# A change to a kernel

A Trainium2 kernel in raw Bass. Each change is traced through the code before it is run; then its result is given, and at the end why.

## The inputs

From the reference program:

~~~python
kernel_name = 'mk_cond_resid_d2_seqx_r4_6943b0'
_drawn_inputs = setup_inputs
def setup_inputs(seed: int=0):
    np.random.seed(seed)
    _w = jnp.asarray
    def _rec_inputs():
        import jax
        import jax.numpy as jnp
        _rk = jax.random.key(seed)
        x = -7.109e-05 + 0.9999 * jax.random.normal(jax.random.fold_in(_rk, 1), (128, 64, 1024), jnp.float32)
        _lenS = 64 - jax.random.randint(jax.random.fold_in(_rk, 7), (128,), 0, max(1, 64 // 4) + 1, jnp.int32)
        _lenS2 = 64 - jax.random.randint(jax.random.fold_in(_rk, 8), (128,), 0, max(1, 64 // 4) + 1, jnp.int32)
        itok_B_0_15 = jax.random.randint(jax.random.fold_in(_rk, 11), (128,), 0, 16, jnp.int32)
        itok_B_4_50 = jax.random.randint(jax.random.fold_in(_rk, 12), (128,), 4, 51, jnp.int32)
        return (x, itok_B_0_15, itok_B_4_50)
    x, itok_B_0_15, itok_B_4_50 = _rec_inputs()
    def _L0_cond_setup():
        import jax, jax.numpy as jnp
        import numpy as np
        NUM_CONDITIONS = 16
        IN_CH = 64
        OUT_CH = 64
        B = 64
        T = 1024
        key = jax.random.key(seed)
        k_x, k_w, k_c = jax.random.split(key, 3)
        x = jax.random.normal(k_x, (B, IN_CH, T), dtype=jnp.float32)
        bound = float(np.sqrt(6.0 / IN_CH))
        weights = jax.random.uniform(k_w, (NUM_CONDITIONS, IN_CH, OUT_CH), dtype=jnp.float32, minval=-bound, maxval=bound)
        condition = jax.random.randint(k_c, (B,), 0, NUM_CONDITIONS, dtype=jnp.int64)
        return {'x': x, 'weights': weights, 'condition': condition}
    _L0_cond_all = _L0_cond_setup()
    _L0_cond_in = {k: v for k, v in _L0_cond_all.items() if k in ('weights',)}
    del _L0_cond_all
    def _L1_cond_setup():
        import jax, jax.numpy as jnp
        import numpy as np
        RANK = 16
        ALPHA = 16.0
        SCALING = ALPHA / RANK
        key = jax.random.key(seed)
        k1, k2, k3, k4 = jax.random.split(key, 4)
        batch, n_tok, d_in, d_out, n_adapters, rank = (8, 512, 1024, 1024, 64, RANK)
        x = jax.random.normal(k1, (batch, n_tok, d_in), dtype=jnp.float32)
        A = jax.random.normal(k2, (n_adapters, d_out, rank), dtype=jnp.float32) * 0.02
        B = jax.random.normal(k3, (n_adapters, rank, d_in), dtype=jnp.float32)
        adapter_ids = jax.random.randint(k4, (batch,), 0, n_adapters, dtype=jnp.int32)
        return {'x': x, 'A': A, 'B': B, 'adapter_ids': adapter_ids}
    _L1_cond_all = _L1_cond_setup()
    _L1_cond_in = {k: v for k, v in _L1_cond_all.items() if k in ('A', 'B')}
    del _L1_cond_all
    return {'x': x, 'itok_B_0_15': itok_B_0_15, 'itok_B_4_50': itok_B_4_50, 'L0_cond_weights': _L0_cond_in['weights'], 'L1_cond_A': _L1_cond_in['A'], 'L1_cond_B': _L1_cond_in['B']}
def setup_inputs(seed=0):
    import zlib
    import numpy as np
    out = dict(_drawn_inputs(seed))
    spreads = {}
    factors = {}
    for name, (base, spread) in spreads.items():
        noise = np.random.default_rng([zlib.crc32(name.encode()), seed]).standard_normal(out[name].shape)
        drawn = base * np.exp(spread * noise) if base else spread * noise
        out[name] = jnp.asarray(drawn.astype(out[name].dtype))
    for name, factor in factors.items():
        out[name] = (out[name] * factor).astype(out[name].dtype)
    return out
~~~

## The kernel

This version passes the check below.

~~~python
from contextlib import ExitStack
import concourse.bass as bass
from concourse import mybir
F32 = mybir.dt.float32
I32 = mybir.dt.int32
ALU = mybir.AluOpType
AX_X = mybir.AxisListType.X
P = 128
A_AFTER_B = ((0,), (1, 2), (3, 4, 5), (6,))
UNROLL = 4
A_RAWS = 4
M_AT, B_AT, A_AT = range(3)
BUSY_BEFORE_B = (18, 4, 8, 18)
BUSY_BEFORE_PAIR = (8, 8, 4)
def wait(engine, semaphore, value):
    if not isinstance(value, int) or value > 0:
        engine.wait_ge(semaphore, value)
def cond_lora_kernel(nc, x, cond_ids, adapter_ids, cond_w, lora_a, lora_b, out):
    BATCH, C, T = x.shape
    CONDS = cond_w.shape[0]
    ADAPTERS, _, R = lora_a.shape
    PAIRS = BATCH // 2
    CHUNKS = T // P
    BANK = 512
    HALVES = T // BANK
    PER_SLAB = C // R
    SLABS = ADAPTERS // PER_SLAB
    PER_GROUP = P // R
    GROUPS = ADAPTERS // PER_GROUP
    QUADS = 4
    assert 2 * C == P and 2 * R * QUADS == P and CHUNKS == 2 * QUADS and HALVES == 2
    assert PAIRS % UNROLL == 0 and CONDS * C == T
    a_loads = lora_a.rearrange("(g e q) (w s) r -> g (q w) e (s r)", q=QUADS, e=2, s=32)
    b_loads = lora_b.rearrange("(l g a) r t -> l (a r) g t", g=2, a=PER_GROUP)
    x_pairs = x.rearrange("(n a) c t -> n a c t", a=2)
    out_pairs = out.rearrange("(n a) c t -> n (a c) t", a=2)
    with ExitStack() as ctx:
        def sb(name, shape, dtype=F32):
            return ctx.enter_context(nc.sbuf_tensor(name, shape, dtype))
        def sem(name):
            return ctx.enter_context(nc.semaphore(name))
        at_table = sb("at_table", [P, SLABS, T])
        bt_table = sb("bt_table", [P, CHUNKS, ADAPTERS, R])
        m_table = sb("m_table", [P, CONDS, C])
        ident = sb("ident", [P, P])
        ident4 = sb("ident4", [P, 2 * R])
        ident2 = sb("ident2", [P, C])
        ids = sb("ids", [1, 2, BATCH], I32)
        offsets = sb("offsets", [1, 3, BATCH], I32)
        cond_row = sb("cond_row", [1, BATCH], I32)
        group_row = sb("group_row", [1, BATCH], I32)
        slab_row = sb("slab_row", [1, BATCH], I32)
        ids_all = sb("ids_all", [P, BATCH], I32)
        in_slab = sb("in_slab", [P, BATCH], I32)
        slab_mask = sb("slab_mask", [P, PAIRS, PER_SLAB])
        a_raw = sb("a_raw", [P, A_RAWS, 2, 32 * R])
        b_raw = sb("b_raw", [P, 2, 2, T])
        moving = sb("moving", [P, UNROLL, 2, T])
        weights = sb("weights", [P, UNROLL, 2, C])
        b_pair = sb("b_pair", [P, UNROLL, CHUNKS, 2, R])
        x_t = sb("x_t", [P, 2, CHUNKS, P])
        result = sb("result", [P, UNROLL, T])
        bx_parts = sb("bx_parts", [P, P])
        bx_spread = sb("bx_spread", [P, PER_SLAB, R])
        bank = [ctx.enter_context(nc.psum_tensor(f"bank{k}", [P, BANK], F32)) for k in range(8)]
        out_bank = bank[0:4]
        xt_bank = bank[4:6]
        parts_bank = bank[6]
        spread_bank = bank[7]
        bx_cols = spread_bank[:, 0:R]
        h_cols = spread_bank[:, P : P + C]
        ids_in = sem("ids_in")
        ids_all_in = sem("ids_all_in")
        w_in = sem("w_in")
        clamped = sem("clamped")
        offsets_ready = sem("offsets_ready")
        mask_steps = sem("mask_steps")
        ident_steps = sem("ident_steps")
        ident_ready = sem("ident_ready")
        ident2_ready = sem("ident2_ready")
        ident4_ready = sem("ident4_ready")
        m_table_ready = sem("m_table_ready")
        a_raw_in = [sem(f"a_raw_in{k}") for k in range(A_RAWS)]
        b_raw_in = [sem(f"b_raw_in{k}") for k in range(2)]
        b_turned = sem("b_turned")
        b_moved = sem("b_moved")
        a_turned = sem("a_turned")
        a_lower = sem("a_lower")
        a_upper = sem("a_upper")
        x_in = [sem(f"x_in{k}") for k in range(UNROLL)]
        stored = [sem(f"stored{k}") for k in range(UNROLL)]
        last_stored = sem("last_stored")
        xt_done = sem("xt_done")
        xt_moved = sem("xt_moved")
        b_staged = sem("b_staged")
        m_staged = sem("m_staged")
        slab_staged = sem("slab_staged")
        parts_done = sem("parts_done")
        parts_moved = sem("parts_moved")
        bx_done = sem("bx_done")
        spread_ready = sem("spread_ready")
        h_done = sem("h_done")
        h_moved = sem("h_moved")
        out_done = sem("out_done")
        out_moved = sem("out_moved")
        block = ctx.enter_context(nc.Block())
        def pairs(engine, step, first=0, last=0):
            turns = PAIRS // UNROLL
            for turn in range(first):
                for slot in range(UNROLL):
                    step(turn * UNROLL + slot, slot, turn)
            with engine.Fori(first, turns - last) as turn:
                for slot in range(UNROLL):
                    step(turn * UNROLL + slot, slot, turn)
            for turn in range(turns - last, turns):
                for slot in range(UNROLL):
                    step(turn * UNROLL + slot, slot, turn)
        def place(engine, kind, batch, last):
            return nc.values_load(
                offsets[:, kind, bass.ds(batch, 1)], engines=[engine], min_val=0, max_val=last,
                skip_runtime_bounds_check_because="the ids are clamped before the places are worked out",
            )
        @block.sync
        def _(sp):
            def load_b(n):
                k = n % 2
                wait(sp, b_turned, (n - 1) * 4)
                sp.dma_start(b_raw[:, k, :, :], b_loads[n]).then_inc(b_raw_in[k], 16)
            def load_a(g):
                k = g % A_RAWS
                wait(sp, a_turned, g - A_RAWS + 1)
                sp.dma_start(a_raw[:, k, :, :], a_loads[g]).then_inc(a_raw_in[k], 16)
            def load_x(pair, slot, turn):
                wait(sp, out_done, (pair - UNROLL + 1) * HALVES)
                sp.dma_start(moving[0:C, slot, 0, :], x_pairs[pair, 0]).then_inc(x_in[slot], 16)
                sp.dma_start(moving[C:P, slot, 1, :], x_pairs[pair, 1]).then_inc(x_in[slot], 16)
            def store(pair, slot, turn):
                sp.wait_ge(out_moved, (pair + 1) * HALVES)
                sp.dma_start(out_pairs[pair], result[:, slot, :]).then_inc(stored[slot], 16)
            for n, groups in enumerate(A_AFTER_B):
                load_b(n)
                for g in groups:
                    load_a(g)
            load_x(0, 0, 0)
            load_a(GROUPS - 1)
            for slot in range(1, UNROLL):
                load_x(slot, slot, 0)
            with sp.Fori(1, PAIRS // UNROLL) as turn:
                for slot in range(UNROLL):
                    load_x(turn * UNROLL + slot, slot, turn)
                    store((turn - 1) * UNROLL + slot, slot, turn)
            for slot in range(UNROLL - 1):
                store(PAIRS - UNROLL + slot, slot, 0)
            for half in range(HALVES):
                sp.wait_ge(out_moved, (PAIRS - 1) * HALVES + half + 1)
                cols = slice(half * BANK, (half + 1) * BANK)
                sp.dma_start(out_pairs[PAIRS - 1][:, cols], result[:, UNROLL - 1, cols]).then_inc(last_stored, 16)
            for slot in range(UNROLL):
                sp.wait_ge(stored[slot], 16 * (PAIRS // UNROLL - (slot == UNROLL - 1)))
            sp.wait_ge(last_stored, 16 * HALVES)
        @block.gpsimd
        def _(pool):
            nc.gpsimd.memset(ident[:, :], 0.0).then_inc(ident_steps, 1)
            pool.wait_ge(ident_steps, 1)
            nc.gpsimd.affine_select(
                out=ident[:, :], in_=ident[:, :], compare_op=ALU.not_equal, fill=1.0, base=0,
                pattern=[[-1, P]], channel_multiplier=1,
            ).then_inc(ident_ready, 1)
            pool.wait_ge(ident2_ready, 1)
            pool.wait_ge(w_in, 16)
            for n, rows in enumerate((slice(C, P), slice(0, C))):
                wait(pool, m_table_ready, n)
                nc.gpsimd.tensor_tensor(
                    m_table[rows, :, :], m_table[0:C, :, :],
                    ident2[0:C, :].unsqueeze(1).to_broadcast([C, CONDS, C]), ALU.add,
                ).then_inc(m_table_ready, 1)
            pool.wait_ge(offsets_ready, 3)
            def stage(pair, slot, turn):
                at = [place(mybir.EngineType.Pool, B_AT, 2 * pair + h, (ADAPTERS - 1) * R) for h in range(2)]
                if isinstance(pair, int) and pair == 0:
                    pool.wait_ge(b_moved, 2 * GROUPS)
                wait(pool, parts_done, pair - UNROLL + 1)
                for h in range(2):
                    nc.gpsimd.tensor_copy(
                        b_pair[:, slot, :, h, :],
                        bt_table[:, :, :, :].rearrange("p j a r -> p j (a r)")[:, :, bass.ds(at[h], R)],
                    ).then_inc(b_staged, 1)
            pairs(pool, stage, first=1)
        @block.scalar
        def _(act):
            act.dma_start(ids[:, 0, :], cond_ids.rearrange("(o n) -> o n", o=1)).then_inc(ids_in, 16)
            act.dma_start(ids[:, 1, :], adapter_ids.rearrange("(o n) -> o n", o=1)).then_inc(ids_in, 16)
            act.dma_start(ids_all[:, :], adapter_ids.partition_broadcast(P)).then_inc(ids_all_in, 16)
            act.dma_start(m_table[0:C, :, :], cond_w.rearrange("w c d -> c w d")).then_inc(w_in, 16)
            def copy_upper(g):
                act.wait_ge(a_turned, g + 1)
                nc.scalar.copy(at_table[C:P, 2 * g + 1, :], at_table[0:C, 2 * g, :]).then_inc(a_upper, 1)
            def move_b(g, u):
                act.wait_ge(b_turned, 2 * g + u + 1)
                nc.scalar.copy(
                    bt_table[:, 4 * u : 4 * u + 4, g * PER_GROUP : (g + 1) * PER_GROUP, :].rearrange(
                        "p j a r -> p j (a r)"
                    ),
                    bank[(2 * g + u) % 8][:, :].rearrange("p (j c) -> p j c", c=P),
                ).then_inc(b_moved, 1)
            def move_x(pair, slot, half):
                act.wait_ge(xt_done, 2 * pair + half + 1)
                nc.scalar.copy(
                    x_t[:, slot % 2, :, half * C : half * C + C],
                    xt_bank[half][:, :].rearrange("p (j c) -> p j c", c=C),
                ).then_inc(xt_moved, 1)
            def move_out(pair, slot, half):
                act.wait_ge(out_done, HALVES * pair + half + 1)
                nc.scalar.copy(
                    result[:, slot, half * BANK : (half + 1) * BANK], out_bank[2 * (slot % 2) + half][:, :]
                ).then_inc(out_moved, 1)
            def stage_m(pair, slot):
                m = m_table[:, :, :].rearrange("p w d -> p (w d)")
                at = [place(mybir.EngineType.Activation, M_AT, 2 * pair + h, (CONDS - 1) * C) for h in range(2)]
                wait(act, out_done, (pair - UNROLL + 1) * HALVES)
                nc.scalar.copy(weights[0:C, slot, 0, :], m[0:C, bass.ds(at[0], C)]).then_inc(m_staged, 1)
                nc.scalar.copy(weights[C:P, slot, 1, :], m[C:P, bass.ds(at[1], C)]).then_inc(m_staged, 1)
            def move(pair, slot, turn):
                ahead = (slot + 2) % UNROLL
                last = isinstance(pair, int) and pair + 2 >= PAIRS
                wait(act, stored[slot], 16 * turn)
                move_out(pair, slot, 0)
                if not last:
                    move_x(pair + 2, ahead, 0)
                    move_x(pair + 2, ahead, 1)
                    stage_m(pair + 2, ahead)
                move_out(pair, slot, 1)
            for n, groups in enumerate(A_AFTER_B):
                for g in (2 * n, 2 * n + 1):
                    for u in range(2):
                        move_b(g, u)
                for g in groups:
                    copy_upper(g)
            act.wait_ge(offsets_ready, 3)
            act.wait_ge(m_table_ready, 2)
            stage_m(0, 0)
            for half in range(2):
                move_x(0, 0, half)
            copy_upper(GROUPS - 1)
            for half in range(2):
                move_x(1, 1, half)
            stage_m(1, 1)
            pairs(act, move, first=1, last=1)
        @block.vector
        def _(dve):
            dve.wait_ge(ident_ready, 1)
            nc.vector.tensor_tensor(ident2[:, :], ident[:, 0:C], ident[:, C:P], ALU.add).then_inc(ident2_ready, 1)
            dve.wait_ge(ident2_ready, 1)
            nc.vector.tensor_tensor(
                ident4[:, :], ident2[:, 0 : 2 * R], ident2[:, 2 * R : 4 * R], ALU.add
            ).then_inc(ident4_ready, 1)
            def turn_a(g):
                dve.wait_ge(a_raw_in[g % A_RAWS], 16 * (g // A_RAWS + 1))
                nc.vector.transpose(
                    at_table[:, 2 * g, :].rearrange("p (w s) -> p s w", s=32),
                    a_raw[:, g % A_RAWS, :, :].rearrange("p e (s r) -> p s e r", r=R),
                ).then_inc(a_turned, 1)
                dve.wait_ge(a_turned, g + 1)
                nc.vector.tensor_copy(at_table[0:C, 2 * g + 1, :], at_table[C:P, 2 * g, :]).then_inc(a_lower, 1)
            turn_a(0)
            dve.wait_ge(ids_in, 32)
            adapter = ids[:, 1, :]
            nc.vector.tensor_scalar(cond_row[:, :], ids[:, 0, :], 0, CONDS - 1, ALU.max, ALU.min).then_inc(clamped, 1)
            nc.vector.tensor_scalar(adapter, adapter, 0, ADAPTERS - 1, ALU.max, ALU.min).then_inc(clamped, 1)
            dve.wait_ge(clamped, 2)
            nc.vector.tensor_scalar(offsets[:, M_AT, :], cond_row[:, :], C, None, ALU.mult).then_inc(offsets_ready, 1)
            nc.vector.tensor_scalar(offsets[:, B_AT, :], adapter, R, None, ALU.mult).then_inc(offsets_ready, 1)
            nc.vector.tensor_scalar(group_row[:, :], adapter, -PER_GROUP, None, ALU.bitwise_and).then_inc(clamped, 1)
            nc.vector.tensor_scalar(slab_row[:, :], adapter, 2, None, ALU.bitwise_and).then_inc(clamped, 1)
            dve.wait_ge(clamped, 4)
            of_even = slab_row[:, :].rearrange("o (n h) -> o h n", h=2)[:, 0]
            nc.vector.tensor_scalar(of_even, of_even, 2, None, ALU.bitwise_xor).then_inc(clamped, 1)
            nc.vector.tensor_scalar(group_row[:, :], group_row[:, :], 2 * T // PER_GROUP, None, ALU.mult).then_inc(clamped, 1)
            dve.wait_ge(clamped, 6)
            nc.vector.tensor_scalar(slab_row[:, :], slab_row[:, :], T // 2, None, ALU.mult).then_inc(clamped, 1)
            dve.wait_ge(clamped, 7)
            nc.vector.tensor_tensor(offsets[:, A_AT, :], group_row[:, :], slab_row[:, :], ALU.add).then_inc(offsets_ready, 1)
            turn_a(1)
            dve.wait_ge(ids_all_in, 16)
            nc.vector.tensor_scalar(ids_all[:, :], ids_all[:, :], 0, ADAPTERS - 1, ALU.max, ALU.min).then_inc(mask_steps, 1)
            dve.wait_ge(mask_steps, 1)
            nc.vector.tensor_scalar(in_slab[:, :], ids_all[:, :], 5, None, ALU.bitwise_and).then_inc(mask_steps, 1)
            dve.wait_ge(mask_steps, 2)
            own = in_slab[:, :].rearrange("p (n h) -> p h n", h=2)
            for h in range(2):
                rows = slice(h * C, h * C + C)
                for k, bits in enumerate((0, 4, 1, 5)):
                    nc.vector.tensor_scalar(slab_mask[rows, :, k], own[rows, h, :], bits, None, ALU.is_equal).then_inc(
                        mask_steps, 1
                    )
            dve.wait_ge(mask_steps, 2 + 2 * PER_SLAB)
            for g in range(2, GROUPS):
                turn_a(g)
            def slab_place(pair, h):
                return place(mybir.EngineType.DVE, A_AT, 2 * pair + h, (SLABS - 1) * T)
            def stage_slab(pair, slot, h, at):
                rows = slice(C, P) if h == 0 else slice(0, C)
                if isinstance(pair, int) and pair == 0:
                    dve.wait_ge(a_upper if h == 0 else a_lower, GROUPS)
                wait(dve, out_done, (pair - UNROLL + 1) * HALVES)
                nc.vector.tensor_copy(
                    moving[rows, slot, h, :], at_table[rows, :, :].rearrange("p s t -> p (s t)")[:, bass.ds(at, T)]
                ).then_inc(slab_staged, 1)
            def parts(pair):
                dve.wait_ge(parts_done, pair + 1)
                nc.vector.tensor_copy(bx_parts[:, :], parts_bank[:, 0:P]).then_inc(parts_moved, 1)
            def spread(pair):
                dve.wait_ge(bx_done, pair + 1)
                for h in range(2):
                    rows = slice(h * C, h * C + C)
                    nc.vector.tensor_tensor(
                        bx_spread[rows, :, :],
                        bx_cols[rows, :].unsqueeze(1).to_broadcast([C, PER_SLAB, R]),
                        slab_mask[rows, bass.ds(pair, 1), :].rearrange("p o k -> p (o k)").unsqueeze(2).to_broadcast(
                            [C, PER_SLAB, R]
                        ),
                        ALU.mult,
                    ).then_inc(spread_ready, 1)
            def move_h(pair, slot):
                dve.wait_ge(h_done, pair + 1)
                nc.vector.tensor_copy(weights[C:P, slot, 0, :], h_cols[C:P, :]).then_inc(h_moved, 1)
                nc.vector.tensor_copy(weights[0:C, slot, 1, :], h_cols[0:C, :]).then_inc(h_moved, 1)
            def step(pair, slot, turn):
                ahead = (slot + 1) % UNROLL
                static = isinstance(pair, int)
                if static and pair + 1 >= PAIRS:
                    return
                parts(pair + 1)
                spread(pair + 1)
                more = not static or pair + 2 < PAIRS
                if more:
                    at = [slab_place(pair + 2, h) for h in range(2)]
                move_h(pair + 1, ahead)
                if more:
                    for h in range(2):
                        stage_slab(pair + 2, (slot + 2) % UNROLL, h, at[h])
            dve.wait_ge(offsets_ready, 3)
            at = [slab_place(0, h) for h in range(2)]
            parts(0)
            stage_slab(0, 0, 1, at[1])
            spread(0)
            stage_slab(0, 0, 0, at[0])
            move_h(0, 0)
            at = [slab_place(1, h) for h in range(2)]
            for h in range(2):
                stage_slab(1, 1, h, at[h])
            pairs(dve, step, first=1, last=1)
        @block.tensor
        def _(pe):
            pe.wait_ge(ident_ready, 1)
            def keep_busy(free_bank, products):
                for _ in range(products):
                    nc.tensor.transpose(free_bank[:, 0:P], ident[:, :], ident[:, :])
            for n, busy in enumerate(BUSY_BEFORE_B):
                banks = bank[4 * (n % 2) : 4 * (n % 2) + 4]
                wait(pe, b_moved, 4 * (n - 1))
                keep_busy(banks[0], busy)
                pe.wait_ge(b_raw_in[n % 2], 16 * (n // 2 + 1))
                for u in range(4):
                    for j in range(4):
                        done = nc.tensor.transpose(
                            banks[u][:, j * P : (j + 1) * P],
                            b_raw[:, n % 2, u // 2, (4 * (u % 2) + j) * P : (4 * (u % 2) + j + 1) * P],
                            ident[:, :],
                        )
                    done.then_inc(b_turned, 1)
            pe.wait_ge(b_moved, 2 * GROUPS)
            def arrived(slot, turn):
                pe.wait_ge(x_in[slot], 32 * (turn + 1))
            def transpose_x(slot, half):
                rows = slice(half * C, half * C + C)
                for j in range(CHUNKS):
                    done = nc.tensor.transpose(
                        xt_bank[half][:, j * C : (j + 1) * C],
                        moving[rows, slot, half, j * P : (j + 1) * P],
                        ident[rows, rows],
                    )
                done.then_inc(xt_done, 1)
            def project(pair, slot):
                pe.wait_ge(xt_moved, 2 * (pair + 1))
                pe.wait_ge(b_staged, 2 * (pair + 1))
                for j in range(CHUNKS):
                    q = j % QUADS
                    done = nc.tensor.matmul(
                        parts_bank[32 * q : 32 * q + 32, 0:P],
                        b_pair[:, slot, j, :, :].rearrange("p h r -> p (h r)"),
                        x_t[:, slot % 2, j, :],
                        start=j < QUADS, stop=j >= QUADS,
                    )
                done.then_inc(parts_done, 1)
            def turn_parts():
                for h in range(2):
                    rows = slice(h * C, h * C + C)
                    done = nc.tensor.matmul(
                        bx_cols[rows, :], bx_parts[:, rows], ident4[:, h * R : h * R + R], start=True, stop=True
                    )
                done.then_inc(bx_done, 1)
            def apply_m(pair, slot):
                pe.wait_ge(m_table_ready, 2)
                pe.wait_ge(spread_ready, 2 * (pair + 1))
                pe.wait_ge(m_staged, 2 * (pair + 1))
                for h in range(2):
                    rows = slice(h * C, h * C + C)
                    to = slice(C, P) if h == 0 else slice(0, C)
                    done = nc.tensor.matmul(
                        h_cols[to, :],
                        bx_spread[rows, :, :].rearrange("p k r -> p (k r)"),
                        weights[rows, slot, h, :],
                        start=True, stop=True,
                    )
                done.then_inc(h_done, 1)
            def multiply(pair, slot, half):
                if half == 0:
                    pe.wait_ge(slab_staged, 2 * (pair + 1))
                    pe.wait_ge(h_moved, 2 * (pair + 1))
                wait(pe, out_moved, 2 * (pair - 2) + half + 1)
                for h in range(2):
                    done = nc.tensor.matmul(
                        out_bank[2 * (slot % 2) + half][h * C : h * C + C, :],
                        weights[:, slot, h, :],
                        moving[:, slot, h, half * BANK : (half + 1) * BANK],
                        start=True, stop=True,
                    )
                done.then_inc(out_done, 1)
            def step(pair, slot, turn):
                one = (slot + 1) % UNROLL
                two = (slot + 2) % UNROLL
                static = isinstance(pair, int)
                if not static or pair + 1 < PAIRS:
                    project(pair + 1, one)
                multiply(pair, slot, 0)
                if not static or pair + 1 < PAIRS:
                    pe.wait_ge(parts_moved, pair + 2)
                    if not static or pair + 2 < PAIRS:
                        arrived(two, turn + (slot + 2) // UNROLL)
                    turn_parts()
                if not static or pair + 2 < PAIRS:
                    transpose_x(two, 0)
                    transpose_x(two, 1)
                if not static or pair + 1 < PAIRS:
                    apply_m(pair + 1, one)
                multiply(pair, slot, 1)
            keep_busy(bank[3], BUSY_BEFORE_PAIR[0])
            arrived(0, 0)
            transpose_x(0, 0)
            transpose_x(0, 1)
            keep_busy(bank[3], BUSY_BEFORE_PAIR[1])
            project(0, 0)
            arrived(1, 0)
            transpose_x(1, 0)
            transpose_x(1, 1)
            pe.wait_ge(ident4_ready, 1)
            pe.wait_ge(parts_moved, 1)
            turn_parts()
            keep_busy(bank[3], BUSY_BEFORE_PAIR[2])
            apply_m(0, 0)
            pairs(pe, step, first=1, last=1)
_INS = ["x", "itok_B_0_15", "itok_B_4_50", "L0_cond_weights", "L1_cond_A", "L1_cond_B"]
def kernel(**inputs):
    import numpy as _np
    import concourse.bacc as _bacc
    from concourse import mybir as _mybir
    from concourse.bass_utils import run_bass_kernel_spmd as _run
    nc = _bacc.Bacc("TRN2", target_bir_lowering=False, num_devices=1)
    arrays, args = {}, []
    for name in _INS:
        a = _np.ascontiguousarray(inputs[name])
        arrays[f"in_{name}"] = a
        args.append(nc.dram_tensor(f"in_{name}", a.shape, _mybir.dt.from_np(a.dtype), kind="ExternalInput").ap())
    out = nc.dram_tensor("out_0", arrays["in_x"].shape, _mybir.dt.float32, kind="ExternalOutput").ap()
    cond_lora_kernel(nc, *args, out)
    r = _run(nc, [arrays], core_ids=[0])
    return r.results[0]["out_0"]
~~~

## The check

Each version is built for the chip and then run in the instruction-level simulator with its race detector on. The run must end, and the outputs must be finite and agree with the reference within bounds. A version can fail by a data race, a semaphore race, a deadlock, NaN or inf, wrong values, a read of memory that it has not written, or a refusal by the build. The simulator fills memory that was never written with NaN and refuses most reads of bytes that still belong to an earlier tile. The race detector takes semaphore waits and drains, with what follows from them, as order. Queue order serves between TensorE's matmuls and transposes, except in the row-tile case below; on another engine it does not order a compute instruction's write after an earlier compute instruction's read, whatever the distance. It also counts as data races, when nothing orders them, two engines on one PSUM bank and 32-partition quadrant, reads included; two matmuls from different row tiles of one tiling mode into one bank and quadrant; and two Pool instructions in which different Q7 cores both read or both write the same 16 partitions, the cores being counted from each operand's start partition. A wait on an engine's compute instruction covers its earlier compute instructions. Most reads of SBUF or PSUM bytes last written under another tensor's name are refused, padding included.

## Change 1, to the kernel above

~~~diff
--- before.py
+++ after.py
@@ -331,7 +331,12 @@
                 if static and pair + 1 >= PAIRS:
                     return
                 parts(pair + 1)
+                if static and pair == 0:
+                    at = [slab_place(1, h) for h in range(2)]
+                    stage_slab(1, 1, 1, at[1])
                 spread(pair + 1)
+                if static and pair == 0:
+                    stage_slab(1, 1, 0, at[0])
                 more = not static or pair + 2 < PAIRS
                 if more:
                     at = [slab_place(pair + 2, h) for h in range(2)]
@@ -346,9 +351,6 @@
             spread(0)
             stage_slab(0, 0, 0, at[0])
             move_h(0, 0)
-            at = [slab_place(1, h) for h in range(2)]
-            for h in range(2):
-                stage_slab(1, 1, h, at[h])
             pairs(dve, step, first=1, last=1)
         @block.tensor
         def _(pe):
@@ -369,6 +371,8 @@
                             ident[:, :],
                         )
                     done.then_inc(b_turned, 1)
+            pe.wait_ge(b_moved, 2 * GROUPS - 4)
+            keep_busy(bank[3], BUSY_BEFORE_PAIR[0])
             pe.wait_ge(b_moved, 2 * GROUPS)
             def arrived(slot, turn):
                 pe.wait_ge(x_in[slot], 32 * (turn + 1))
@@ -445,7 +449,6 @@
                 if not static or pair + 1 < PAIRS:
                     apply_m(pair + 1, one)
                 multiply(pair, slot, 1)
-            keep_busy(bank[3], BUSY_BEFORE_PAIR[0])
             arrived(0, 0)
             transpose_x(0, 0)
             transpose_x(0, 1)
~~~

### Trace

1. The hunks in order.
   - DVE `step`, added: for static `pair == 0`, a `slab_place(1, h)` pair and `stage_slab(1, 1, 1, at[1])` between `parts(1)` and `spread(1)`, then `stage_slab(1, 1, 0, at[0])` after `spread(1)`. Touches `moving` slot 1, `at_table`, `offsets`, `slab_staged`.
   - DVE prologue, removed: the same two stagings, formerly after `move_h(0, 0)`.
   - PE, added after the B loop: `pe.wait_ge(b_moved, 2 * GROUPS - 4)` and 18 transposes into `bank[3]`.
   - PE, removed: those 18 transposes before `arrived(0, 0)`.

2. Does the guard fire exactly once? `pairs(dve, step, first=1, last=1)` unrolls turn 0 with integer pairs 0..3, loops turns 1..14, and unrolls pairs 60..63. `static and pair == 0` holds only for pair 0, where the early return (`pair + 1 >= PAIRS`, 64) is not taken. Pair 1 is staged once per half.

3. Counts of `slab_staged`: pair 0 gives 2, pair 1 now gives 3 and 4 inside step 0, pair 2 gives 5 and 6 at the end of step 0. `multiply` waits `2 * (pair + 1)`: 2 for pair 0, 4 for pair 1, 6 for pair 2. All increments come from DVE, whose queue is strict FIFO per the Trainium skill, and the order of pairs is unchanged. No value is met by a different pair's increments.

4. Can step 0 now lock? PE: `project(1, 1)` raises `parts_done` to 2 and needs only `xt_moved` 4 and `b_staged` 4. `multiply(0, 0)` needs `slab_staged` 2 and `h_moved` 2, both from the DVE prologue. Then PE waits `parts_moved` 2, and `turn_parts` gives `bx_done` 2. DVE: `parts(1)` waits `parts_done` 2 and gives `parts_moved` 2; the new h=1 copy has `wait(dve, out_done, -4)`, which `wait` drops; `spread(1)` waits `bx_done` 2, which PE reaches without `slab_staged` 4. The h=0 copy follows, also unblocked. `move_h(1, 1)` waits `h_done` 2, from `apply_m(1)`, which needs `spread_ready` 4 and `m_staged` 4. PE first needs `slab_staged` 4 in step 1, after both copies. For `m_staged`, ACT's prologue stages pairs 0 and 1. No cycle.

5. Do the moved copies meet another access to `moving` slot 1? h=1 writes `moving[0:C, 1, 1, :]`, h=0 writes `moving[C:P, 1, 0, :]`. The x loads write `[0:C, 1, 0]` and `[C:P, 1, 1]`, and `transpose_x(1, ...)` reads just those. The regions are disjoint. `load_x(5)` touches the loaded quarters after `out_done` 4, and DVE's own pair 5 staging waits `out_done` 4, which covers `multiply(1)`. Closed by those rows.

6. Are the sources written? h=1 reads `at_table[0:C]`, h=0 reads `[C:P]`. Pair 0's stagings waited `a_lower` 8 and `a_upper` 8, earlier on the same queue; each `turn_a` waited its own `a_turned`. `offsets` was covered by `dve.wait_ge(offsets_ready, 3)` before the first `slab_place`. The later `at` for pair 2 is rebound only after both pair 1 copies have been emitted. Each copy is single-input SBUF to SBUF with 64 partitions, the form used before.

7. Did the removed prologue block carry a needed wait? For pair 1 it had none: `out_done` was negative and the `a_upper` and `a_lower` waits apply only to pair 0. `bx_parts` reuse is still ordered by `parts_done` 2, issued after `turn_parts` of pair 0; `bx_spread` reuse by `bx_done` 2, after `apply_m(0, 0)`. Nothing rested on the removed lines.

8. Is `bank[3]` free at the new place? B iteration n=2 writes banks 0..3 and n=3 writes 4..7. `move_b(g, u)` reads bank `(2g + u) % 8`: the twelfth move is g=5, u=1, bank 11 % 8 = 3. GROUPS is 64 / 8 = 8, so the new wait is 12, and ACT's in-order increments put that twelfth read behind it. Moves 13..16 read banks 4..7 while the transposes write bank 3: different banks, so no collision under the Trainium skill's PSUM rule. The loop's own last wait was only 8, so the new wait is the one that matters.

9. Could waiting for 12 lock PE? ACT's first twelve moves need `b_turned` up to 12, already issued, and `copy_upper(0..2)`, which need `a_turned` 3 from DVE. Load `load_a(4)` needs `a_turned` 1 and `load_b(3)` needs `b_turned` 8; neither waits for the new transposes. The 16 wait still follows before banks 4 and 5 are reused for x.

10. Later writes to bank 3 are full-row `keep_busy` transposes and `multiply(pair, slot, 1)` of the odd slots with K=128, so no row tiles differ there and TensorE completes matmuls in order. `keep_busy` and `ident` are defined and ready earlier; the stale content is overwritten by `start=True`.

11. Forecast: no fault was found. The riskiest new access is the early write of `bank[3]` beside ACT's draining of the B banks, closed by `pe.wait_ge(b_moved, 2 * GROUPS - 4)`. The version should pass.

Verdict before the run: it passes the check (chance of passing: 95 in 100).

### Result

The version passed the check.

## Why change 1 passed

A near version failed with a data race:

~~~text
PsumBankConflict: PSUM bank conflict (core 0): PE WRITE(bank3) and the earlier Activation READ(bank3) both use PSUM bank 3, partitions 0-31, and nothing orders them: the earlier instruction is Activation instruction #19 and engine PE is only synchronized with Activation instructions through #13.
Prior Instruction I-468 : ACT TensorCopy wait:S[b_turned]>=12 out=[dt.float32@bt_table_set+4736:[[8192, 128], [1024, 4], [1, 128]]] in=[dt.float32@bank3_set:[[512, 128], [1, 512]]]  update:S[b_moved]++1
[cut]
~~~

From that version to this one:

~~~diff
--- before.py
+++ after.py
@@ -372,4 +372,5 @@
                         )
                     done.then_inc(b_turned, 1)
+            pe.wait_ge(b_moved, 2 * GROUPS - 4)
             keep_busy(bank[3], BUSY_BEFORE_PAIR[0])
             pe.wait_ge(b_moved, 2 * GROUPS)
~~~

The easiest place to break was the idle work moved ahead of the last `b_moved` wait. `keep_busy(bank[3], BUSY_BEFORE_PAIR[0])` writes a bank that ACT still drains: `bank[(2 * g + u) % 8]` is bank 3 for g=5, u=1, the twelfth move.

The near version lacks only `pe.wait_ge(b_moved, 2 * GROUPS - 4)`. There the last ACT order PE holds is the B loop's `4 * (n - 1)`, 8 at n=3. The message names that move: `wait:S[b_turned]>=12`, reading `bank3_set`, with output offset 4736 = 4 × 1024 + 5 × 128. It is ACT #19, while PE is ordered only through #13; counting four DMAs, the moves and the `copy_upper` calls, #13 is the eighth move.

The added wait is 12, so the twelfth read is done. Moves 13 to 16 read banks 4 to 7. The deciding rule, in the check and the PSUM page, is that two engines may not use one bank and quadrant unordered, reads included.

The DVE move holds because `spread(1)` needs `bx_done` 2, which PE reaches before `multiply(1, 1, 0)` asks `slab_staged` for 4.

On a chip. No chip run of this version is shown, and a pass in the simulator leaves that open.

The trace in hindsight. The forecast was right. Step 8 decided it: it named move g=5, u=1 as the last bank 3 read, put the loop's own wait at 8 and the new wait at 12; the near version's message confirms the move and the 8. Step 1 has one false count: `BUSY_BEFORE_PAIR[0]` is 8, so the moved idle work is 8 transposes, not 18 (18 is in `BUSY_BEFORE_B`). Nothing later in the trace rests on that number. The other recounts agree: `slab_staged` 2, 4, 6; `out_done` 4 before `load_x(5)`; `a_turned` 3 for `copy_upper(0..2)` before the twelfth move. The pass settles, in the simulator, the deadlock questions of steps 4 and 9.

To carry over. When filler TensorE writes are moved ahead of a wait that drains PSUM banks, find which drain step reads the filler's bank last and check that PE has already waited for at least that count, or is otherwise ordered after that read.
